# A change to a kernel

A Trainium2 kernel in raw Bass. Each change is traced through the code before it is run; then its result is given, and at the end why.

## The inputs

From the reference program:

~~~python
kernel_name = 'mk_macaron_d1_jaxref_r4_59a0f5'
~~~

The reference program's inputs, by name, type and shape:

~~~text
L0_attn_x: float32 [8, 1024, 256]
L0_attn_W: float32 [256, 256]
L0_attn_k_norm_w: float32 [16]
L0_attn_o_norm_w: float32 [256]
L0_attn_o_norm_b: float32 [256]
L0_attn_eta_raw: float32 [16]
L0_attn_lam_logit: float32 [16]
L0_ffn_wf: float32 [256, 256]
L0_ffn_uf: float32 [256, 256]
L0_ffn_bf: float32 [256]
L0_ffn_wi: float32 [256, 256]
L0_ffn_ui: float32 [256, 256]
L0_ffn_bi: float32 [256]
L0_ffn_wc: float32 [256, 256]
L0_ffn_uc: float32 [256, 256]
L0_ffn_bc: float32 [256]
L0_ffn_wo: float32 [256, 256]
L0_ffn_uo: float32 [256, 256]
L0_ffn_bo: float32 [256]
L0_ffn_in_c: float32 [256]
~~~

## The kernel

This version passes the check below. Parts that the changes do not touch are left out, as marked.

~~~python
from contextlib import ExitStack
import concourse.bass as bass
from concourse import mybir
F32 = mybir.dt.float32
I32 = mybir.dt.int32
ALU = mybir.AluOpType
ACT = mybir.ActivationFunctionType
AX = mybir.AxisListType
P = 128
B, L, D, H = 8, 1024, 256, 16
HD = D // H
KT = D // P
NB = L // P
C = 16
Q = 4
SETS = 4
LS = P // SETS
CHUNKS = L // 32
LN_EPS = 1e-5
RMS_EPS = 1.1920928955078125e-07
MAGIC = float(0x5F3759DF)
WF, WI, WC, WO, WS, UF, UI, UC, UO = range(9)
class Link:
    def __init__(self, eng, sem, base):
        self.eng, self.sem, self.at = eng, sem, base
    def __call__(self, ins):
        ins.then_inc(self.sem, 1)
        self.at = self.at + 1
        return self.at
    def wait(self):
        self.eng.wait_ge(self.sem, self.at)
    def wait_pos(self):
        wait_pos(self.eng, self.sem, self.at)
RSQRT_OPS = 11
LN_OPS = RSQRT_OPS + 1
def rsqrt(eng, link, y, x, a, src, eps, scale, ops):
    for k in ops:
        if k == 0:
            ins = eng.tensor_scalar(x, src, scale, eps, ALU.mult, ALU.add)
        elif k == 1:
            ins = eng.tensor_scalar(y.bitcast(I32), x.bitcast(I32), -0.5, MAGIC, ALU.mult, ALU.add)
        elif k % 3 == 2:
            ins = eng.tensor_tensor(a, y, y, ALU.mult)
        elif k % 3 == 0:
            ins = eng.scalar_tensor_tensor(out=a, in0=a, scalar=-0.5, in1=x, op0=ALU.mult, op1=ALU.mult)
        else:
            ins = eng.scalar_tensor_tensor(out=y, in0=a, scalar=1.5, in1=y, op0=ALU.add, op1=ALU.mult)
        link(ins)
        if k < ops[-1]:
            link.wait()
class LayerNorm:
    def __init__(self, stats, name, sem):
        self.x, self.a, self.rs, self.nm = (stats[:, k, :] for k in range(4))
        self.found, self.applied = sem(f"{name}_found"), sem(f"{name}_applied")
        self.bn_done = sem(f"{name}_bn_done")
    def stats_bn(self, dve, n, src, stats):
        link = Link(dve, self.bn_done, 16 * n)
        for b in range(8):
            link(dve.bn_stats(stats[:, b, 0:6], src[:, b, :]))
    def coefficients_bn(self, dve, n, stats):
        link = Link(dve, self.bn_done, 16 * n + 8)
        link.wait()
        for b in range(8):
            link(dve.bn_aggr(stats[:, b, 6:8], stats[:, b, 0:6]))
        link.wait()
        wait_pos(dve, self.applied, 8 * n)
        link = Link(dve, self.found, n * LN_OPS)
        rsqrt(dve, link, self.rs, self.x, self.a, stats[:, :, 7], LN_EPS, 1.0, range(RSQRT_OPS))
        link.wait()
        link(dve.scalar_tensor_tensor(out=self.nm, in0=stats[:, :, 6], scalar=-1.0, in1=self.rs,
                                      op0=ALU.mult, op1=ALU.mult))
    def apply(self, act, n, dst, src, tiles):
        act.wait_ge(self.found, (n + 1) * LN_OPS)
        for b in tiles:
            act.activation(dst[:, b, :], src[:, b, :], ACT.Identity, bias=self.nm[:, b:b + 1],
                           scale=self.rs[:, b:b + 1]).then_inc(self.applied, 1)
class Block:
    def __init__(self, n):
        self.n, self.p = n, n % 2
        self.real = 0 <= n < NB
        self.reuses = n >= 2
        self.landed = 16 * (n // 2 + 1)
        self.quarters_landed = 4 * self.landed
    def ahead(self, d):
        return Block(self.n + d)
def wait_pos(eng, sem, value):
    if value > 0:
        eng.wait_ge(sem, value)
class Bank:
    def __init__(self, k, ps, sem):
        self.ps, self.full, self.read = ps, sem(f"bank{k}_full"), sem(f"bank{k}_read")
PERIOD = {0: ([(2, "g3")], [(1, "ln2")]),
          1: ([(3, "ta4"), (2, "gt0")], [(2, "gt1"), (3, "ta5"), (2, "inv1"), (1, "apply")]),
          2: ([(1, "lt0"), (3, "ta6")], [(1, "lt1"), (2, "al"), (1, "square"), (2, "inv2")]),
          3: ([(3, "ta7"), (1, "v01")], [(1, "v23"), (2, "inv3"), (1, "sums")]),
          4: ([(2, "tt0")], [(2, "tt1"), (1, "rms"), (1, "key")]),
          5: ([(2, "ta0")], [(1, "keys"), (2, "ta1"), (-1, "ln1")]),
          6: ([(1, "kt0"), (2, "ta2")], [(1, "kt1"), (1, "km0"), (-1, "lc1")]),
          7: ([(1, "g0"), (-1, "ap0")], [(1, "g1"), (1, "km1"), (-1, "ap1")])}
LAST_GRAM, LAST_UNIT = [(1, "g2")], [(2, "ta3")]
GRAMS = ("g0", "g1", "g2", "g3")
UNITS = tuple(f"ta{m}" for m in range(8))
HOPS = 2 * CHUNKS
TILE = 8
SOLO = NB
JOIN = TILE * SOLO
FIRST_HOP = JOIN + 1
SECOND = JOIN + 2 * TILE
AT_POST = TILE
END = SECOND + TILE * NB + 3
def hop_at(i):
    s = i - FIRST_HOP
    return s if 0 <= s < HOPS else None
def pair_of(name):
    return (0, 1) if name.endswith("0") else (2, 3)
def fill_table():
    table, counts, turn, behind_hop, ahead_of_hop = {}, [0] * 8, {}, {}, {}
    last_hop = None
    def put(bank, *key):
        table[key] = (bank, counts[bank])
        counts[bank] += 1
        if bank >= 4:
            behind_hop[key] = last_hop
    def singles(banks, *keys):
        for key in keys:
            k = turn.get(banks, 0)
            put(banks[k % len(banks)], *key)
            turn[banks] = k + 1
    def pairs(banks, *keys):
        for key in keys:
            for par in range(2):
                put(banks[par], *key, par)
    def four(name, n, js=range(4)):
        return [(name, n, j) for j in js]
    def piece(name, n):
        if not 0 <= n < NB:
            return
        if name[:2] in ("gt", "tt", "lt", "kt"):
            singles((4, 5), *four(name[:2], n, pair_of(name)))
        elif name == "al":
            singles((4, 5), ("al", n))
        elif name in ("v01", "v23"):
            singles((4, 5), *four("v", n, (0, 1) if name == "v01" else (2, 3)))
        elif name in GRAMS:
            pairs((6, 7), ("g", n, int(name[1])))
        elif name in UNITS:
            m = int(name[2])
            put(6 + m % 2, "ta", n, m)
    singles((4, 5), *four("fr1", 0))
    for b in range(SOLO):
        for t in range(TILE):
            if t == 0 and b > 0:
                singles((4, 5), *four("fr1", b, (2, 3)))
            for behind, name in PERIOD[t][0]:
                piece(name, b - behind)
            if (b, t) == (0, 4):
                singles((4, 5), ("tab", 0))
            for behind, name in PERIOD[t][1]:
                piece(name, b - behind)
        for behind, name in LAST_GRAM:
            piece(name, b - behind)
        if b + 1 < NB:
            singles((4, 5), *four("fr1", b + 1, (0, 1)))
        for behind, name in LAST_UNIT:
            piece(name, b - behind)
        singles((4, 5), ("ct1", b))
    for i in range(JOIN, END):
# ... lines 168 to 171 left out
        if n < 0:
            for behind, name in PERIOD[t][0]:
                piece(name, b - behind)
        if hop_at(i) is not None:
            last_hop = hop_at(i)
            ahead_of_hop[last_hop] = list(counts)
        if n >= 0:
            for behind, name in PERIOD[t][0]:
                piece(name, b - behind)
        for behind, name in PERIOD[t][1]:
            piece(name, b - behind)
        if t == TILE - 1:
# ... lines 184 to 192 left out
def build(nc, x, weights, cols, rows, lanes, out):
    ctx = ExitStack()
    with ctx:
        def sb(name, shape):
            return ctx.enter_context(nc.sbuf_tensor(name, shape, F32))[:]
        def sem(name):
            return ctx.enter_context(nc.semaphore(name))
        x1_d = nc.dram_tensor("x1_scratch", (NB, P, B, D), F32).ap()
        xs_d = nc.dram_tensor("xs_scratch", (CHUNKS, P, LS * 32), F32).ap()
        kg_d = nc.dram_tensor("kg_scratch", (NB, P, 2 * P * HD), F32).ap()
        e_d = nc.dram_tensor("e_scratch", (2, P, P * HD), F32).ap()
        alpha_d = nc.dram_tensor("alpha_scratch", (NB, P, P), F32).ap()
# ... lines 205 to 226 left out
        alpha_l = sb("alpha_l", [P, P])
        rms = sb("rms", [P, P])
        BD = B * D
        io = sb("ffn_rows", [P, 4 * BD])
        def rows_of(k):
            return io[:, k * BD:(k + 1) * BD].rearrange("p (b d) -> p b d", b=B)
        def cols_of(v):
            return v.rearrange("p (k b c) -> p k b c", k=KT, b=B)
        xn, xt = rows_of(0), [rows_of(2), rows_of(3)]
        xn_flat = io[:, 0:BD]
        gates = [sb(f"gates{q}", [P, 3, D]) for q in range(2)]
# ... lines 238 to 250 left out
        key_rows = sb("key_rows", [P, BD])
# ... lines 252 to 259 left out
        psum = ctx.enter_context(nc.psum_tensor("ps", [P, 8 * 512], F32))[:]
        ps = [psum[:, 512 * k:512 * k + 512] for k in range(8)]
        bank = [Bank(k, ps[k], sem) for k in range(8)]
        FILL, BEHIND_HOP, AHEAD_OF_HOP = fill_table()
        z_done = sem("p2_z_done")
        def refill(pe, *key):
            k, o = FILL[key]
            wait_pos(pe, bank[k].read, o)
            if BEHIND_HOP.get(key) is not None:
                pe.wait_ge(z_done, SETS * min(BEHIND_HOP[key] + 1, HOPS - 1))
            return bank[k]
        def filled(eng, *key):
            k, o = FILL[key]
            eng.wait_ge(bank[k].full, o + 1)
            return bank[k]
        def emptied(eng, *key):
            k, o = FILL[key]
            eng.wait_ge(bank[k].read, o + 1)
        def by_turns(name):
            return [sem(f"{name}{p}") for p in range(2)]
        x_in = by_turns("p1_x_in")
        GATES = [(w, u, j * D + m * P, m) for w, u, j in ((WF, UF, 0), (WI, UI, 1)) for m in range(KT)]
        CAND = [(WC, UC, m * P, m) for m in range(KT)]
        XMM = [(0, w, col, m, k) for w, _, col, m in GATES for k in range(KT)] + \
              [(1, w, col, m, k) for w, _, col, m in CAND for k in range(KT)]
        CMM = [(0, u, col, m, k) for _, u, col, m in GATES for k in range(KT)] + \
              [(1, u, col, m, k) for _, u, col, m in CAND for k in range(KT)]
        NX, FI = len(XMM), len(GATES) * KT
        class Ffn:
            def __init__(self, tag, fr, ct, hs, solo, stats, xnT):
                self.fr, self.ct, self.hs = fr, ct, hs
                self.solo, self.xnT = solo, xnT
                self.ln = LayerNorm(stats, f"{tag}_ln", sem)
                self.fi_full, self.fi_read = sem(f"{tag}_fi_full"), sem(f"{tag}_fi_read")
                self.g_full, self.g_read = sem(f"{tag}_g_full"), sem(f"{tag}_g_read")
                self.products, self.c_done = sem(f"{tag}_fc_ig"), sem(f"{tag}_c_done")
                self.h_full = sem(f"{tag}_h_full")
                self.h_read, self.h_act, self.x_done = sem(f"{tag}_h_read"), sem(f"{tag}_h_act"), sem(f"{tag}_x_done")
            def fi_b(self, b):
                return [ps[0], ps[1]] if b.n < self.solo else [ps[0]]
            def g_b(self, b):
                return [ps[2], ps[3]] if b.n < self.solo else [ps[1]]
            def h_b(self, b):
                return [ps[0], ps[2], ps[1], ps[3]] if b.n < self.solo else [ps[0], ps[1], ps[0], ps[1]]
            def freed(self, b, t):
                return (3, 5)[t] if b.n < self.solo else 5
            def pe_front(self, pe, b, fills):
                for j in fills:
                    r, k = j // 2, j % 2
                    pe.wait_ge(self.ln.applied, 8 * b.n + 4 * r + 4)
                    dst = refill(pe, self.fr, b.n, j)
                    for e in range(4):
                        mm = pe.transpose(dst.ps[:, e * P:(e + 1) * P], xn[:, 4 * r + e, k * P:(k + 1) * P], ident)
                    mm.then_inc(dst.full, 1)
            def act_front(self, act, b, fills):
                for j in fills:
                    r, k = j // 2, j % 2
                    if j in (0, 2):
                        wait_pos(act, self.h_full, 4 * (b.n - len(self.xnT)) + 2 + j)
                    src = filled(act, self.fr, b.n, j)
                    act.copy(self.xnT[b.n % len(self.xnT)][:, k, 4 * r:4 * r + 4, :],
                             src.ps.rearrange("p (r c) -> p r c", r=4)).then_inc(src.read, 1)
            def act_apply(self, act, b, tiles):
                if b.n > 0:
                    filled(act, self.fr, b.n - 1, 3)
                self.ln.apply(act, b.n, xn, xt[b.p], tiles)
            def pe_step(self, pe, b, t, lo=0, hi=2 * NX):
                fi_b, g_b = self.fi_b(b), self.g_b(b)
# ... lines 328 to 330 left out
                for x in range(lo, hi):
# ... lines 332 to 334 left out
                    if x == 0:
# ... lines 336 to 338 left out
                        if t < turns:
                            wait_pos(pe, self.h_read, 5 * (b.n - 1) + self.freed(b, t))
                        else:
                            pe.wait_ge(self.fi_read, 8 * b.n + t - turns + 1)
                    if x == FI and t > 0:
                        wait_pos(pe, self.g_read, 8 * b.n + t - turns + 1)
                    if x == NX:
                        pe.wait_ge(self.c_done, 8 * b.n + t)
                    rhs = self.xnT[b.n % len(self.xnT)][:, k, t, :] if x < NX else cst[:, k * P:(k + 1) * P]
                    mm = pe.matmul(banks[g][:, col:col + P], wt[:, w, k, m * P:(m + 1) * P], rhs,
                                   start=(x in (0, FI)), stop=(k == KT - 1 and (t == 0 or x >= NX)),
                                   skip_group_check=True)
                    last = x + (NX if t == 0 else 0)
                    if last in (NX + FI - 1, 2 * NX - 1):
                        mm.then_inc(full[g], 1)
            def act_step(self, act, b, t, parts=(0, 1)):
                q = t % 2
                fi_b, g_b = self.fi_b(b), self.g_b(b)
                fi, gb = fi_b[t % len(fi_b)], g_b[t % len(g_b)]
                bias = bias0 if t == 0 else colv
                if 0 in parts:
                    act.wait_ge(self.fi_full, 8 * b.n + t + 1)
# ... lines 361 to 373 left out
            def dve_step(self, dve, b, t, parts=(0, 1)):
                q = t % 2
                if 0 in parts:
                    dve.wait_ge(self.fi_read, 8 * b.n + t + 1)
                    if t == 0:
                        for m in range(KT):
                            a = dve.tensor_scalar(fc[:, m * P:(m + 1) * P], gates[q][:, 0, m * P:(m + 1) * P],
                                                  colv[:, 3, m:m + 1], None, ALU.mult)
                    else:
                        dve.wait_ge(self.c_done, 8 * b.n + t)
                        a = dve.tensor_tensor(fc, gates[q][:, 0, :], cst, ALU.mult)
# ... lines 385 to 390 left out
            def pe_cterm(self, pe, b):
                pe.wait_ge(self.c_done, 8 * b.n + 8)
                dst = refill(pe, self.ct, b.n)
                for k in range(KT):
                    mm = pe.matmul(dst.ps[:, 0:D], cst[:, k * P:(k + 1) * P], wt[:, UO, k, :],
                                   start=(k == 0), stop=(k == KT - 1))
                mm.then_inc(dst.full, 1)
            def pe_h(self, pe, b, j):
                if j == 0:
                    pe.wait_ge(self.fi_read, 8 * b.n + 8)
                h_b = self.h_b(b)
                if h_b[j] is self.g_b(b)[-1]:
                    pe.wait_ge(self.g_read, 8 * b.n + 8)
                if j >= 2 and h_b[j] is h_b[j - 2]:
                    pe.wait_ge(self.h_read, 5 * b.n + j)
                for e in range(2):
                    for k in range(KT):
                        mm = pe.matmul(h_b[j][:, e * D:(e + 1) * D], self.xnT[b.n % len(self.xnT)][:, k, 2 * j + e, :], wt[:, WO, k, :],
                                       start=(e == 0 and k == 0), stop=(k == KT - 1), skip_group_check=True)
                mm.then_inc(self.h_full, 1)
            def dve_cterm(self, dve, b):
                src = filled(dve, self.ct, b.n)
                wait_pos(dve, self.h_read, 5 * b.n)
                dve.tensor_tensor(cterm, src.ps[:, 0:D], rowv[:, 0, :], ALU.add).then_inc(src.read, 1)
            def dve_h(self, dve, b, j):
                dve.wait_ge(self.h_full, 4 * b.n + j + 1)
                emptied(dve, self.ct, b.n)
                wait_pos(dve, self.x_done, 4 * b.n + j + 1 - len(self.hs))
                dve.tensor_tensor(self.hs[j % len(self.hs)], self.h_b(b)[j].rearrange("p (e d) -> p e d", e=2),
                                  cterm.unsqueeze(1).to_broadcast([P, 2, D]), ALU.add).then_inc(self.h_read, 2 if j == 0 else 1)
            def act_h(self, act, b, j):
                act.wait_ge(self.h_read, 5 * b.n + j + 2)
                h = self.hs[j % len(self.hs)]
                act.activation(h, h, ACT.Tanh).then_inc(self.h_act, 1)
            def dve_x(self, dve, b, j):
                dve.wait_ge(self.h_act, 4 * b.n + j + 1)
                v = xt[b.p][:, 2 * j:2 * j + 2, :]
                dve.scalar_tensor_tensor(out=v, in0=self.hs[j % len(self.hs)], scalar=0.5, in1=v,
                                         op0=ALU.mult, op1=ALU.add).then_inc(self.x_done, 1)
        ff = Ffn("f1", "fr1", "ct1", hs, SOLO, stats_buf[0], [cols_of(io[:, BD:2 * BD])])
        x_out = by_turns("p1_x_out")
        kg_out, xs_stored, alpha_out = sem("p1_kg_out"), sem("p1_xs_stored"), sem("p1_alpha_out")
        x1_in, o_out = by_turns("p2_x1_in"), by_turns("p2_out")
        ln2 = LayerNorm(stats_buf[1], "p1_ln2", sem)
        sq_done, ms_done, key_done, kg_done, halves, g_half, solved = (
            sem(f"p1_{k}") for k in ("sq_done", "ms_done", "key_done", "kg_done", "halves", "g_half", "solved"))
        KEY_OPS, KG_OPS = 2, 4
        MS_OPS = 1 + RSQRT_OPS
        SOLVE = 2 + 2 * (C - 2)
        xn2 = key_rows.rearrange("p (b d) -> p b d", b=B)
        xn2T = key_cols.rearrange("p (k b c) -> p k b c", k=KT, b=B)
        keyT = key_cols.rearrange("p (g t) -> p g t", t=P)
        keyTm = key_half.rearrange("p (e g t) -> p e g t", e=2, t=P)
        invT = inv_cols.rearrange("p (l w) -> p l w", w=2 * C)
        gram = key_rows.rearrange("p (l i) -> p l i", i=C)
        xs_rows = xs_out.rearrange("p (r t k) -> p r k t", r=2, t=32)
        inv4 = inv.rearrange("p (n j i) -> p n j i", j=C, i=C)
        def by_head(v):
            return v.rearrange("p (g d) -> p g d", d=HD)
        def kv_of(n):
            return kv[n % 2].rearrange("p (l w) -> p l w", w=2 * HD)
        def gram_of(f, par):
            gh, pp = f // 2, f % 2
            v = gram.rearrange("p (g r e) i -> p g r e i", r=4, e=2)
            return v[:, 8 * gh:8 * gh + 8, 2 * pp + par, :, :]
        def fills_of(name):
            return (0, 1) if name.endswith("01") else (2, 3)
        def prep_dve(dve, n, name):
            b = Block(n)
            link = Link(dve, ms_done, n * MS_OPS)
            if name == "ln2":
                dve.wait_ge(ff.x_done, 4 * (n + 1))
                ln2.stats_bn(dve, n, xt[b.p], bn_buf[0])
                ln2.coefficients_bn(dve, n, bn_buf[0])
            elif name == "ln1":
                dve.wait_ge(x_in[b.p], b.quarters_landed)
                ff.ln.stats_bn(dve, n, xt[b.p], bn_buf[3])
            elif name == "lc1":
                ff.ln.coefficients_bn(dve, n, bn_buf[3])
            elif name == "sums":
                dve.wait_ge(sq_done, n + 1)
                wait_pos(dve, key_done, KEY_OPS * n)
                link(dve.tensor_reduce(rms, by_head(key_half), AX.X, ALU.add))
            elif name == "rms":
                dve.wait_ge(ff.x_done, 4 * (n + 1))
                link = Link(dve, ms_done, n * MS_OPS + 1)
                link.wait()
                rsqrt(dve, link, rms, rms_x, rms_a, rms, RMS_EPS, 1.0 / HD, range(RSQRT_OPS))
            elif name == "key":
                dve.wait_ge(ms_done, (n + 1) * MS_OPS)
                filled(dve, "lt", n, 3)
                dve.wait_ge(sq_done, n + 1)
                dve.tensor_tensor(by_head(key_rows), by_head(key_rows), rms.unsqueeze(2).to_broadcast([P, P, HD]), ALU.mult).then_inc(key_done, 1)
            elif name == "keys":
                dve.wait_ge(key_done, KEY_OPS * n + 1)
                if n >= 2:
                    filled(dve, "ta", n - 2, 6)
                    filled(dve, "ta", n - 2, 7)
                dve.tensor_tensor(kv_of(n).rearrange("p (b h) w -> p b h w", h=H)[:, :, :, 0:HD], key_rows.rearrange("p (b h d) -> p b h d", h=H, d=HD),
                                  lam_tok.unsqueeze(1).unsqueeze(3).to_broadcast([P, B, H, HD]), ALU.mult).then_inc(key_done, 1)
            elif name in ("km0", "km1"):
                gh = int(name[2])
                emptied(dve, "kt", n, 2)
                emptied(dve, "kt", n, 3)
                if gh == 0:
                    dve.wait_ge(ms_done, n * MS_OPS + 1)
                else:
                    filled(dve, "g", n, 1, 0)
                    filled(dve, "g", n, 1, 1)
                for e in range(2):
                    dve.tensor_scalar(keyTm[:, e, :, :], keyT[:, 8 * gh:8 * gh + 8, :], w_mask[:, e:e + 1], None, ALU.mult).then_inc(halves, 1)
            elif name in GRAMS:
                f = int(name[1])
                for par in range(2):
                    dve.wait_ge(g_half, 8 * n + 2 * f + par + 1)
                    src = filled(dve, "g", n, f, par)
                    dve.scalar_tensor_tensor(out=gram_of(f, par),
                                             in0=src.ps.rearrange("p (g e i) -> p g e i", e=2, i=2 * C)[:, :, :, C:2 * C],
                                             scalar=mask[:, 1:2], in1=gram_of(f, par),
                                             op0=ALU.mult, op1=ALU.add).then_inc(src.read, 1)
        def prep_pool(pool, n, name):
            if name == "keys":
                wait_pos(pool, kg_out, 64 * n)
                pool.wait_ge(key_done, KEY_OPS * n + 1)
                for r in range(KG_OPS):
                    pool.tensor_tensor(kg_rows.rearrange("p (b h w) -> p b h w", h=H, w=2 * HD)[:, 2 * r:2 * r + 2, :, 0:HD],
                                       key_rows.rearrange("p (b h d) -> p b h d", h=H, d=HD)[:, 2 * r:2 * r + 2, :, :],
                                       g_tok.unsqueeze(1).unsqueeze(3).to_broadcast([P, 2, H, HD]), ALU.mult).then_inc(kg_done, 1)
        def prep_pe(pe, n, name):
            if name in ("lt0", "lt1"):
                if name == "lt0":
                    pe.wait_ge(ln2.applied, 8 * n + 4)
                else:
                    pe.wait_ge(ln2.applied, 8 * n + 8)
                for j in pair_of(name):
                    r, k = j // 2, j % 2
                    dst = refill(pe, "lt", n, j)
                    for e in range(4):
                        mm = pe.transpose(dst.ps[:, e * P:(e + 1) * P], xn2[:, 4 * r + e, k * P:(k + 1) * P], ident)
                    mm.then_inc(dst.full, 1)
            elif name in ("v01", "v23"):
                for j in fills_of(name):
                    if j == 0:
                        emptied(pe, "lt", n, 2)
                        emptied(pe, "lt", n, 3)
                    dst = refill(pe, "v", n, j)
                    for e in range(2):
                        for k in range(KT):
                            mm = pe.matmul(dst.ps[:, e * D:(e + 1) * D], xn2T[:, k, 2 * j + e, :], wt[:, WS, k, :],
                                           start=(e == 0 and k == 0), stop=(k == KT - 1), skip_group_check=True)
                    mm.then_inc(dst.full, 1)
            elif name in ("kt0", "kt1"):
                if name == "kt0":
                    pe.wait_ge(key_done, KEY_OPS * n + 1)
                for j in pair_of(name):
                    dst = refill(pe, "kt", n, j)
                    for e in range(4):
                        mm = pe.transpose(dst.ps[:, e * P:(e + 1) * P], key_rows[:, (4 * j + e) * P:(4 * j + e + 1) * P], ident)
                    mm.then_inc(dst.full, 1)
            elif name in GRAMS:
                gram_pe(pe, n, int(name[1]))
        def gram_pe(pe, n, f):
            gh, pp = f // 2, f % 2
            pe.wait_ge(halves, 4 * n + 2 * gh + 2)
            dst = [refill(pe, "g", n, f, par) for par in range(2)]
            mm = [None, None]
            for g in range(8):
                for q in range(Q):
                    for par in range(2):
                        row = slice(32 * (2 * pp + par), 32 * (2 * pp + par) + 32)
                        tok = slice(32 * q, 32 * q + 32)
                        mm[par] = pe.matmul(dst[par].ps[tok, 64 * g:64 * g + 64].rearrange("p (e i) -> p e i", e=2),
                                            keyT[row, 8 * gh + g, tok], keyTm[row, :, g, tok],
                                            start=True, stop=True, skip_group_check=True)
            for par in range(2):
                mm[par].then_inc(dst[par].full, 1)
        def prep_act(act, n, name):
            b = Block(n)
            if name == "apply":
                if n > 0:
                    filled(act, "gt", n - 1, 3)
                ln2.apply(act, n, xn2, xt[b.p], range(8))
            elif name in ("ap0", "ap1"):
                ff.act_apply(act, b, range(4 * int(name[2]), 4 * int(name[2]) + 4))
            elif name in ("lt0", "lt1"):
                for j in pair_of(name):
                    r, k = j // 2, j % 2
                    src = filled(act, "lt", n, j)
                    act.copy(xn2T[:, k, 4 * r:4 * r + 4, :], src.ps.rearrange("p (r c) -> p r c", r=4)).then_inc(src.read, 1)
            elif name == "square":
                act.activation(key_half, key_rows, ACT.Square).then_inc(sq_done, 1)
            elif name in ("v01", "v23"):
                for j in fills_of(name):
                    src = filled(act, "v", n, j)
                    if j == 0 and n >= 2:
                        filled(act, "ta", n - 2, 6)
                        filled(act, "ta", n - 2, 7)
                    act.copy(kv_of(n)[:, 32 * j:32 * j + 32, HD:2 * HD], by_head(src.ps)).then_inc(src.read, 1)
            elif name in ("kt0", "kt1"):
                for j in pair_of(name):
                    src = filled(act, "kt", n, j)
                    act.copy(keyT[:, 4 * j:4 * j + 4, :], src.ps.rearrange("p (g t) -> p g t", t=P)).then_inc(src.read, 1)
            elif name in GRAMS:
                f = int(name[1])
                if f == 0:
                    act.wait_ge(key_done, KEY_OPS * (n + 1))
                    act.wait_ge(kg_done, KG_OPS * (n + 1))
                for par in range(2):
                    src = filled(act, "g", n, f, par)
                    act.activation(gram_of(f, par), src.ps.rearrange("p (g e i) -> p g e i", e=2, i=2 * C)[:, :, :, 0:C],
                                   ACT.Copy, scale=mask[:, 0:1]).then_inc(g_half, 1)
        INV = {"inv1": range(C - 2, 10, -1), "inv2": range(10, 4, -1), "inv3": range(4, 0, -1)}
        def diagonal(v):
            return v.rearrange("p n j i -> p n (j i)")[:, :, 0:C * C:C + 1]
        def invT_of(a, j):
            return invT.rearrange("p l w -> p w l")[:, C * a + 4 * j:C * a + 4 * j + 4, :]
        def xs_of(m):
            kh, par = m // 2 % 2, m % 2
            return xs_rows[:, par, 16 * kh:16 * kh + 16, :]
        def solve_dve(dve, n, name):
            base = n * SOLVE
            if name in ("gt0", "gt1"):
                for j in pair_of(name):
                    src = filled(dve, "gt", n, j)
                    dve.tensor_tensor(inv.rearrange("p (n j i) -> p i n j", j=C, i=C)[:, 4 * j:4 * j + 4, :, :],
                                      src.ps.rearrange("p (i n j) -> p i n j", i=4, j=C),
                                      mt.rearrange("p j i -> p i j")[:, 4 * j:4 * j + 4, :].unsqueeze(2).to_broadcast([P, 4, 8, C]),
                                      ALU.mult).then_inc(src.read, 1)
            if name == "gt1":
                link = Link(dve, solved, base)
                emptied(dve, "gt", n, 2)
                emptied(dve, "gt", n, 3)
                link(dve.tensor_scalar(alpha_l.rearrange("p (n i) -> p n i", i=C), diagonal(inv4), sc[:, 3:4], 1.0, ALU.mult, ALU.add))
                link.wait()
                link(dve.memset(diagonal(inv4), 1.0))
            for m in INV.get(name, ()):
                link = Link(dve, solved, base + 2 + 2 * (C - 2 - m))
                w = C - 1 - m
                v = prod[:, 0:8 * m * w].rearrange("p (n j i) -> p n j i", n=8, i=w)
                link.wait()
                link(dve.tensor_tensor(v, inv4[:, :, 0:m, m:m + 1].to_broadcast([P, 8, m, w]),
                                       inv4[:, :, m:m + 1, m + 1:C].to_broadcast([P, 8, m, w]), ALU.mult))
                link.wait()
                link(dve.tensor_tensor(inv4[:, :, 0:m, m + 1:C], inv4[:, :, 0:m, m + 1:C], v, ALU.add))
            if name in ("tt0", "tt1"):
                if n > 0:
                    filled(dve, "ta", n - 1, 6)
                    filled(dve, "ta", n - 1, 7)
                for j in pair_of(name)[1:]:
                    src = filled(dve, "tt", n, j)
                    for a in range(2):
                        ins = dve.tensor_scalar(invT_of(a, j), src.ps.rearrange("p (i l) -> p i l", i=4), mask[:, a:a + 1], None, ALU.mult)
                    ins.then_inc(src.read, 1)
            if name in UNITS and int(name[2]) % 2 == 1:
                m = int(name[2])
                src = filled(dve, "ta", n, m)
                wait_pos(dve, xs_stored, 32 * (2 * n + m // 4))
                dve.tensor_scalar(xs_of(m), src.ps.rearrange("p (k t) -> p k t", t=32), w_x, None, ALU.mult).then_inc(src.read, 1)
        def solve_act(act, n, name):
            if name == "al":
                src = filled(act, "al", n)
                wait_pos(act, alpha_out, 16 * n)
                act.copy(alpha[:, 2, :], src.ps[:, 0:P]).then_inc(src.read, 1)
            if name in ("tt0", "tt1"):
                if n > 0:
                    filled(act, "ta", n - 1, 6)
# ... lines 657 to 667 left out
        def solve_pe(pe, n, name):
            if name in ("gt0", "gt1"):
                emptied(pe, "g", n, 3, 0)
                emptied(pe, "g", n, 3, 1)
                v = gram.rearrange("p l i -> p i l")
                for j in pair_of(name):
# ... lines 674 to 676 left out
                    mm.then_inc(dst.full, 1)
            if name == "al":
                pe.wait_ge(solved, n * SOLVE + 1)
                dst = refill(pe, "al", n)
                pe.transpose(dst.ps[:, 0:P], alpha_l, ident).then_inc(dst.full, 1)
            if name in ("tt0", "tt1"):
                pe.wait_ge(solved, (n + 1) * SOLVE)
                v = inv.rearrange("p (t i) -> p i t", i=C)
# ... lines 685 to 707 left out
        def blocks(count):
            return [Block(i) for i in range(count)]
        def pieces(eng, b, names, prep, solve):
            for behind, name in names:
                if 0 <= b.n - behind < NB:
                    prep(eng, b.n - behind, name)
                    solve(eng, b.n - behind, name)
        def nothing(eng, n, name):
            return None
        def store_x1(sp, b, quarters):
            for j in quarters:
                sp.wait_ge(ff.x_done, 4 * b.n + j + 1)
                sp.dma_start(x1_d[b.n][:, 2 * j:2 * j + 2, :], xt[b.p][:, 2 * j:2 * j + 2, :]).then_inc(x_out[b.p], 16)
        def load_x(sp, b, quarters):
            for j in quarters:
                sp.wait_ge(ln2.applied, 8 * (b.n - 2) + 2 * j + 2)
                sp.wait_ge(x_out[b.p], b.ahead(-2).quarters_landed)
                sp.dma_start(xt[b.p][:, 2 * j:2 * j + 2, :], x_v[b.n][:, 2 * j:2 * j + 2, :]).then_inc(x_in[b.p], 16)
        def store_kg(sp, b, quarters):
            for j in quarters:
                part = slice(j * 2 * BD // 4, (j + 1) * 2 * BD // 4)
                sp.wait_ge(kg_done, KG_OPS * b.n + j + 1)
                sp.dma_start(kg_d[b.n][:, part], kg_rows[:, part]).then_inc(kg_out, 16)
        def store_alpha(sp, b):
            emptied(sp, "al", b.n)
            sp.dma_start(alpha_d[b.n], alpha[:, 2, :]).then_inc(alpha_out, 16)
        def store_xs(sp, b, qp):
            for m in range(4 * qp, 4 * qp + 4):
                emptied(sp, "ta", b.n, m)
            for r in range(2):
                sp.dma_start(xs_d[Q * b.n + 2 * qp + r], xs_out[:, r * C * LS * 2:(r + 1) * C * LS * 2]).then_inc(xs_stored, 16)
        def transfers(sp, b, t):
# ... lines 740 to 746 left out
            if t == 2 and prep.real and not prep.ahead(2).real:
                sp.wait_ge(ln2.applied, 8 * (prep.n + 1))
                sp.wait_ge(x_out[prep.p], prep.quarters_landed)
                sp.dma_start(xt[prep.p], x1_d[prep.n + 2 - NB]).then_inc(x1_in[prep.p], 16)
            if t == 3 and solve.real:
                store_alpha(sp, solve)
            if t in (6, 7) and prep.real:
                store_kg(sp, prep, (2 * t - 12, 2 * t - 11))
        def first_sp(sp):
            for b in blocks(SOLO):
                for t in range(TILE):
                    wait_pos(sp, ff.c_done, 8 * b.n + t)
                    transfers(sp, b, t)
        def first_dve(dve):
            for b in blocks(SOLO):
                for t in range(8):
                    pieces(dve, b, PERIOD[t][0], prep_dve, solve_dve)
                    ff.dve_step(dve, b, t)
                    if b.n == 0:
                        tables_dve(dve, t)
                    if t == 0 and b.ahead(-1).real:
                        for j in (2, 3):
                            ff.dve_x(dve, b.ahead(-1), j)
                    pieces(dve, b, PERIOD[t][1], prep_dve, solve_dve)
                pieces(dve, b, LAST_GRAM + LAST_UNIT, prep_dve, solve_dve)
                ff.dve_cterm(dve, b)
# ... lines 773 to 778 left out
        def first_pool(pool):
            for b in blocks(SOLO):
                for t in range(8):
                    pieces(pool, b, PERIOD[t][1], prep_pool, nothing)
        def first_pe(pe):
            for b in blocks(SOLO):
                for t in range(8):
                    ff.pe_step(pe, b, t, 0, NX)
                    if t == 0 and b.n > 0:
                        ff.pe_front(pe, b, (2, 3))
                    pieces(pe, b, PERIOD[t][0], prep_pe, solve_pe)
                    ff.pe_step(pe, b, t, NX, 2 * NX)
                    if (b.n, t) == (0, 4):
                        tables_pe(pe)
                    pieces(pe, b, PERIOD[t][1], prep_pe, solve_pe)
                ff.pe_h(pe, b, 0)
                pieces(pe, b, LAST_GRAM, prep_pe, solve_pe)
# ... lines 796 to 802 left out
        def first_act(act):
            for b in blocks(SOLO):
                for t in range(8):
                    if t == 0 and b.n > 0:
                        ff.act_front(act, b, (2, 3))
                    pieces(act, b, PERIOD[t][0], prep_act, solve_act)
                    ff.act_step(act, b, t)
                    if t == 0 and b.n > 0:
                        for j in (2, 3):
                            ff.act_h(act, b.ahead(-1), j)
                    pieces(act, b, PERIOD[t][1], prep_act, solve_act)
                pieces(act, b, LAST_GRAM, prep_act, solve_act)
                if b.ahead(1).real:
# ... lines 816 to 823 left out
        E_BANK = ps[3]
        S_BANKS = psum[:, 4 * 512:8 * 512].rearrange("p (k w) -> p k w", w=SETS * HD)
        POST_OPS = 3 * B
# ... lines 827 to 832 left out
        def load_xs(sp, s):
            j, a = divmod(s, 2)
            wait_pos(sp, ks_full, s - 1)
            sp.wait_ge(xs_stored, 32 * (j // 2 + 1))
            sp.dma_start(xsb[:, 2 * C * LS * a:2 * C * LS * a + C * LS], xs_d[j][:, C * LS * a:C * LS * (a + 1)]).then_inc(xs_in[a], 16)
        def load_kg(sp, s):
            j, a = divmod(s, 2)
            n, q = j // Q, j % Q
            wait_pos(sp, kte_full, s - 1)
            sp.wait_ge(kg_out, 64 * (n + 1))
            tok = 32 * q + C * a
            for g in range(Q):
                sp.dma_start(kgb[32 * g + C * a:32 * g + C * a + C, a, :],
                             kg_d[n][tok:tok + C, 8 * P * g:8 * P * (g + 1)]).then_inc(kg_in[a], 16)
# ... lines 847 to 873 left out
        def hop_act(act, s):
            j, a = divmod(s, 2)
            act.wait_ge(ks_full, s + 1)
            wait_pos(act, aligned[a], 16 * Q * j)
            act.copy(es[a], E_BANK).then_inc(e_done, 1)
        def state_of(v, c):
            return v[32 * c:32 * c + HD, :, HD * c:HD * c + HD]
        def by_act(s):
            return range(2, SETS)
        def state_act(act, s):
            if s == HOPS - 1:
                return
            act.wait_ge(kte_full, s + 1)
            for c in by_act(s):
                act.copy(state_of(zbd, c), state_of(S_BANKS, c)).then_inc(z_done, 1)
        def state_dve(dve, s):
            if s == HOPS - 1 or len(by_act(s)) == SETS:
                return
            dve.wait_ge(kte_full, s + 1)
            for c in range(SETS):
                if c not in by_act(s):
                    dve.tensor_copy(state_of(zbd, c), state_of(S_BANKS, c)).then_inc(z_done, 1)
        def hop_sp(sp, s):
            j, a = divmod(s, 2)
            n, q = j // Q, j % Q
            if q == 0 and a == 0:
                wait_pos(sp, y_in, 16 * (n - 1))
            sp.wait_ge(e_done, s + 1)
            for g in range(Q):
                tok = slice(32 * q + C * a, 32 * q + C * a + C)
                sp.dma_start(e_d[n % 2, tok, 4 * P * g:4 * P * (g + 1)],
                             es[a][32 * g + C * a:32 * g + C * a + C, :]).then_inc(aligned[a], 16)
        def post_of(i):
            n, u = divmod(i - FIRST_HOP - AT_POST, TILE)
            return (Block(n), u) if 0 <= n < NB else (None, None)
        def post_dve(dve, i):
            b, u = post_of(i)
# ... lines 911 to 913 left out
            if u == 1:
# ... lines 915 to 921 left out
                ln3.stats_bn(dve, n, xn, bn_buf[1])
            elif u == 2:
                ln3.coefficients_bn(dve, n, bn_buf[1])
            elif u == 5:
                dve.wait_ge(post_done, POST_OPS * (n + 1))
                fg.ln.stats_bn(dve, n, xt[b.p], bn_buf[2])
                fg.ln.coefficients_bn(dve, n, bn_buf[2])
        def post_act(act, i, half):
            b, u = post_of(i)
            if b is None:
                return
            tiles = range(4 * half, 4 * half + 4)
            if u == 3:
                ln3.apply(act, b.n, xn, xn, tiles)
            elif u == 6:
                fg.ln.apply(act, b.n, xn, xt[b.p], tiles)
        def post_pool(pool, i):
            b, u = post_of(i)
# ... lines 940 to 942 left out
            if u == 2:
                pool.wait_ge(x1_in[p], b.landed)
                for r in range(8):
                    pool.tensor_tensor(xt[p][:, r, :], xt[p][:, r, :], rowv[:, 2, :], ALU.add).then_inc(post_done, 1)
            if u == 3:
                for r in range(8):
                    pool.wait_ge(ln3.applied, 8 * n + r + 1)
                    pool.tensor_tensor(xn[:, r, :], xn[:, r, :], rowv[:, 1, :], ALU.mult).then_inc(post_done, 1)
                    pool.wait_ge(post_done, POST_OPS * n + 8 + 2 * r + 1)
                    pool.tensor_tensor(xt[p][:, r, :], xt[p][:, r, :], xn[:, r, :], ALU.add).then_inc(post_done, 1)
        def step_of(i):
            b, t = divmod(i - SECOND, TILE)
            return (Block(b), t) if 0 <= b < NB else (None, t)
        def ending(i):
            b, t = divmod(i - SECOND, TILE)
            return Block(b - 1) if t == 0 and 1 <= b <= NB else None
        def starting(i):
            b, t = step_of(i + 1)
            return b if b is not None and t == 0 else None
        def period_of(i, part):
            b, t = divmod(i, TILE)
            return Block(b), PERIOD[t][part]
        def second_pe(pe):
            for i in range(JOIN, END):
# ... lines 967 to 977 left out
                if b is None:
                    pieces(pe, *period_of(i, 0), prep_pe, solve_pe)
                else:
                    fg.pe_step(pe, b, t, *((0, NX) if t == 0 else (NX, NX + FI)))
                    if t == 0:
                        fg.pe_front(pe, b, (3,))
                if s is not None:
                    hop_update_pe(pe, s)
                if b is not None:
# ... lines 987 to 991 left out
                    if t < 7:
                        fg.pe_step(pe, b, t + 1, FI, NX)
                    else:
                        fg.pe_h(pe, b, 0)
                pieces(pe, *period_of(i, 1), prep_pe, solve_pe)
# ... lines 997 to 1005 left out
        def second_act(act):
            for i in range(JOIN, END):
# ... lines 1008 to 1013 left out
                if b is None:
                    pieces(act, *period_of(i, 0), prep_act, solve_act)
                else:
                    if t == 0:
                        fg.act_front(act, b, (2,))
# ... lines 1019 to 1044 left out
        def second_dve(dve):
            for i in range(JOIN, END):
# ... lines 1047 to 1054 left out
                if b is not None:
                    fg.dve_step(dve, b, t, (0,))
                else:
                    pieces(dve, *period_of(i, 0), prep_dve, solve_dve)
                if s is not None:
# ... lines 1060 to 1078 left out
        def second_pool(pool):
            for i in range(JOIN, END):
                post_pool(pool, i)
                pieces(pool, *period_of(i, 1), prep_pool, nothing)
        def second_sp(sp):
# ... lines 1084 to 1086 left out
            for i in range(JOIN, END):
# ... lines 1088 to 1090 left out
                if u == 0:
# ... lines 1092 to 1094 left out
                    if n == 0:
                        filled(sp, "fr1", NB - 1, 3)
                    else:
                        filled(sp, "fr2", n - 1, 3)
                    sp.dma_start(xn_flat, e_d[n % 2]).then_inc(y_in, 16)
# ... lines 1100 to 1109 left out
                if t == 1 and n >= 0:
                    sp.wait_ge(fg.x_done, 4 * (n + 1))
                    sp.dma_start(out_v[n], xt[n % 2]).then_inc(o_out[n % 2], 16)
                if t == 2 and n >= 0 and n + 2 < NB:
                    sp.wait_ge(o_out[n % 2], Block(n).landed)
                    sp.dma_start(xt[n % 2], x1_d[n + 2]).then_inc(x1_in[n % 2], 16)
            for p in range(2):
                sp.wait_ge(o_out[p], 16 * (NB // 2))
# ... lines 1118 to 1120 left out
        def tables_dve(dve, t):
            if t == 0:
# ... lines 1123 to 1138 left out
                link(dve.memset(mt, 0.0))
            elif t == 1:
                link = Link(dve, cs, TAB_OPS)
                link.wait()
# ... lines 1143 to 1171 left out
                for a in range(2):
                    link(dve.tensor_copy(kgb[:, a, :].rearrange("p (l w) -> p l w", w=2 * HD)[:, :, 0:HD],
                                         unit[1 - a].unsqueeze(1).to_broadcast([P, LS, HD])))
            elif t == 4:
                link = Link(dve, cs, TAB_OPS + C + 18)
                src = filled(dve, "tab", 0)
# ... lines 1178 to 1190 left out
        TAB_OPS = 1 + 4 + 2 * (C - 1) + 4
        sc8 = sb("sc8", [P, 8])
        def tables_pe(pe):
            dst = refill(pe, "tab", 0)
            pe.wait_ge(cs, TAB_OPS)
            for k in range(3):
                mm = pe.transpose(dst.ps[:, k * P:(k + 1) * P], spread3[k], ident)
            mm.then_inc(dst.full, 1)
        with nc.Block() as block:
            @block.sync
            def _(sp):
                for p in range(2):
                    for j in range(4):
                        sp.dma_start(xt[p][:, 2 * j:2 * j + 2, :], x_v[p][:, 2 * j:2 * j + 2, :]).then_inc(x_in[p], 16)
                sp.dma_start(colv[:], cols).then_inc(v_in, 16)
                sp.dma_start(lanev[:], lanes).then_inc(v_in, 16)
                sp.dma_start(rowv[:], rows.rearrange("(o r) d -> o r d", o=1).to_broadcast([P, 4, D])).then_inc(v_in, 16)
                for w in range(9):
                    sp.dma_start(wt[:, w], weights[w].rearrange("(k p) m -> p k m", p=P)).then_inc(w_in, 16)
            @block.gpsimd
            def _(pool):
                nc.gpsimd.memset(ident[:], 0.0).then_inc(id_z, 1)
                pool.wait_ge(id_z, 1)
                nc.gpsimd.affine_select(out=ident[:], in_=ident[:], compare_op=ALU.not_equal, fill=1.0, base=0,
                                        pattern=[[-1, P]], channel_multiplier=1).then_inc(id_d, 1)
            @block.scalar
            def _(act):
                act.wait_ge(v_in, 48)
                nc.scalar.activation(sc[:, 0:1], lanev[:, 0:1], ACT.Sigmoid).then_inc(ca, 1)
                nc.scalar.activation(sc[:, 1:2], lanev[:, 1:2], ACT.Tanh).then_inc(ca, 1)
                ff.act_apply(act, Block(0), range(8))
                ff.act_front(act, Block(0), range(4))
            @block.tensor
            def _(pe):
                pe.wait_ge(w_in, 16 * 9)
                pe.wait_ge(v_in, 48)
                for g, u in enumerate((UF, UI, UC)):
                    for m in range(KT):
                        for k in range(KT):
                            mm = pe.matmul(ps[0][:, g * KT + m:g * KT + m + 1], wt[:, u, k, m * P:(m + 1) * P],
                                           colv[:, 3, k:k + 1], start=(k == 0), stop=(k == KT - 1))
                mm.then_inc(cu, 1)
                pe.wait_ge(id_d, 1)
                ff.pe_front(pe, Block(0), range(4))
            @block.vector
            def _(dve):
                dve.wait_ge(ca, 2)
                prep_dve(dve, 0, "ln1")
                prep_dve(dve, 0, "lc1")
                dve.wait_ge(cu, 1)
                dve.tensor_tensor(bias0[:], ps[0][:, 0:3 * KT].rearrange("p (g m) -> p g m", m=KT),
                                  colv[:, 0:3, :], ALU.add).then_inc(cs, 1)
        with nc.Block() as block:
            @block.sync
            def _(sp):
                first_sp(sp)
                second_sp(sp)
            @block.vector
            def _(dve):
                first_dve(dve)
                second_dve(dve)
            @block.gpsimd
            def _(pool):
                first_pool(pool)
                second_pool(pool)
            @block.scalar
            def _(act):
                first_act(act)
                second_act(act)
            @block.tensor
            def _(pe):
                first_pe(pe)
                second_pe(pe)
def kernel(**a):
# ... lines 1265 to 1270 left out
    arrays = {
# ... lines 1272 to 1275 left out
        "rows": np.ascontiguousarray(np.stack([g[f + "bo"], g["L0_attn_o_norm_w"], g["L0_attn_o_norm_b"],
                                               np.tile(g["L0_attn_k_norm_w"], H)])),
        "lanes": np.ascontiguousarray(np.stack([np.tile(g["L0_attn_lam_logit"], B),
                                                np.tile(g["L0_attn_eta_raw"], B)]).T),
    }
    nc = bacc.Bacc("TRN2", target_bir_lowering=False, num_devices=1)
    args = [nc.dram_tensor(k, v.shape, mybir.dt.from_np(v.dtype), kind="ExternalInput").ap()
            for k, v in arrays.items()]
    out = nc.dram_tensor("out_0", (B, L, D), F32, kind="ExternalOutput").ap()
# ... lines 1285 to 1288 left out
~~~

## The check

Each version is built for the chip and then run in the instruction-level simulator with its race detector on. The run must end, and the outputs must be finite and agree with the reference within bounds. A version can fail by a data race, a semaphore race, a deadlock, NaN or inf, wrong values, a read of memory that it has not written, or a refusal by the build. The simulator fills memory that was never written with NaN and refuses most reads of bytes that still belong to an earlier tile. The race detector takes semaphore waits and drains, with what follows from them, as order. Queue order serves between TensorE's matmuls and transposes, except in the row-tile case below; on another engine it does not order a compute instruction's write after an earlier compute instruction's read, whatever the distance. It also counts as data races, when nothing orders them, two engines on one PSUM bank and 32-partition quadrant, reads included; two matmuls from different row tiles of one tiling mode into one bank and quadrant; and two Pool instructions in which different Q7 cores both read or both write the same 16 partitions, the cores being counted from each operand's start partition. A wait on an engine's compute instruction covers its earlier compute instructions. Most reads of SBUF or PSUM bytes last written under another tensor's name are refused, padding included.

## Change 1, to the kernel above

~~~diff
--- before.py
+++ after.py
@@ -89,14 +89,14 @@
 class Bank:
     def __init__(self, k, ps, sem):
         self.ps, self.full, self.read = ps, sem(f"bank{k}_full"), sem(f"bank{k}_read")
-PERIOD = {0: ([(2, "g3")], [(1, "ln2")]),
-          1: ([(3, "ta4"), (2, "gt0")], [(2, "gt1"), (3, "ta5"), (2, "inv1"), (1, "apply")]),
-          2: ([(1, "lt0"), (3, "ta6")], [(1, "lt1"), (2, "al"), (1, "square"), (2, "inv2")]),
-          3: ([(3, "ta7"), (1, "v01")], [(1, "v23"), (2, "inv3"), (1, "sums")]),
-          4: ([(2, "tt0")], [(2, "tt1"), (1, "rms"), (1, "key")]),
-          5: ([(2, "ta0")], [(1, "keys"), (2, "ta1"), (-1, "ln1")]),
-          6: ([(1, "kt0"), (2, "ta2")], [(1, "kt1"), (1, "km0"), (-1, "lc1")]),
-          7: ([(1, "g0"), (-1, "ap0")], [(1, "g1"), (1, "km1"), (-1, "ap1")])}
+PERIOD = {0: ([(2, "g3")], [(2, "gt0"), (1, "ln2")]),
+          1: ([(3, "ta4")], [(2, "gt1"), (1, "lc2"), (3, "ta5"), (1, "apa")]),
+          2: ([(2, "inv1"), (3, "ta6"), (1, "apb")], [(1, "lt0"), (2, "al"), (1, "square"), (2, "inv2")]),
+          3: ([(1, "lt1"), (3, "ta7")], [(1, "v01"), (1, "sums"), (2, "inv3")]),
+          4: ([(1, "v23")], [(2, "tt0"), (1, "rms"), (1, "key")]),
+          5: ([(2, "tt1"), (-1, "ln1")], [(1, "keys"), (2, "ta0")]),
+          6: ([(1, "kt0"), (2, "ta1"), (-1, "lc1")], [(1, "kt1"), (2, "ta2"), (1, "km0"), (-1, "ap0")]),
+          7: ([(1, "g0"), (-1, "ap1")], [(1, "g1"), (1, "km1")])}
 LAST_GRAM, LAST_UNIT = [(1, "g2")], [(2, "ta3")]
 GRAMS = ("g0", "g1", "g2", "g3")
 UNITS = tuple(f"ta{m}" for m in range(8))
@@ -461,6 +461,7 @@
             if name == "ln2":
                 dve.wait_ge(ff.x_done, 4 * (n + 1))
                 ln2.stats_bn(dve, n, xt[b.p], bn_buf[0])
+            elif name == "lc2":
                 ln2.coefficients_bn(dve, n, bn_buf[0])
             elif name == "ln1":
                 dve.wait_ge(x_in[b.p], b.quarters_landed)
@@ -566,10 +567,10 @@
                 mm[par].then_inc(dst[par].full, 1)
         def prep_act(act, n, name):
             b = Block(n)
-            if name == "apply":
+            if name in ("apa", "apb"):
                 if n > 0:
                     filled(act, "gt", n - 1, 3)
-                ln2.apply(act, n, xn2, xt[b.p], range(8))
+                ln2.apply(act, n, xn2, xt[b.p], range(4) if name == "apa" else range(4, 8))
             elif name in ("ap0", "ap1"):
                 ff.act_apply(act, b, range(4 * int(name[2]), 4 * int(name[2]) + 4))
             elif name in ("lt0", "lt1"):
@@ -578,6 +579,7 @@
                     src = filled(act, "lt", n, j)
                     act.copy(xn2T[:, k, 4 * r:4 * r + 4, :], src.ps.rearrange("p (r c) -> p r c", r=4)).then_inc(src.read, 1)
             elif name == "square":
+                act.wait_ge(ln2.applied, 8 * (n + 1))
                 act.activation(key_half, key_rows, ACT.Square).then_inc(sq_done, 1)
             elif name in ("v01", "v23"):
                 for j in fills_of(name):
~~~

### Trace

1. Hunks.
 - PERIOD: gt0 goes from 1[0] to 0[1], inv1 from 1[1] to 2[0]. lt0 goes to 2[1], lt1 to 3[0], v01 to 3[1], v23 to 4[0]. tt0 goes to 4[1], tt1 to 5[0], ta0 to 5[1], ta1 to 6[0], ta2 to 6[1]. ln1 goes to 5[0], lc1 to 6[0], ap0 to 6[1], ap1 to 7[0]; sums now precedes inv3. Banks 4 to 7 are touched through FILL.
 - prep_dve: ln2 keeps `stats_bn`; the coefficients move to lc2 at 1[1] (bn_buf[0], bn_done, found).
 - prep_act: apply becomes apa (tiles 0-3) at 1[1] and apb (tiles 4-7) at 2[0], writing xn2, that is key_rows.
 - square gains `act.wait_ge(ln2.applied, 8 * (n + 1))`.

2. Does FILL still match PE order? fill_table walks the same PERIOD lists, so the counts move with PE. At b=0, t=4, "tab" lies between the two lists in both places. `refill` waits for `bank[k].read` to reach o, so reads of a bank by ACT and DVE increment serially and `emptied` stays exact.

3. bn statistics. For n=0, b=1: ln2 gives bn_done 8; lc2 builds a Link at 16·0+8, waits, aggregates to 16, waits, then runs 12 found ops. For n=3 the values are 56 and 64. lc2 follows ln2 on DVE with no other user of ln2.bn_done, and rs/nm are rewritten only after `wait_pos(dve, self.applied, 8 * n)`. bn_aggr does overwrite column 6, read by the previous nm op without a DVE wait after it. In between, sums waited sq_done, which follows the ACT apply that waited on found.

4. apa/apb over gram. gram(n-1) shares key_rows. Both halves run `filled(act, "gt", n - 1, 3)`, and PE gt waits `emptied(pe, "g", n, 3, 0)` and par 1, so the DVE gram writes and PE reads precede the overwrite. At b=4, n=3: gt1 of block 2 is PE's 1[1] piece and apa follows in the same slot, with no dependence back from gt1. DVE's gt1 comes before lc2, so apa waits on both in an acyclic order.

5. lt split. lt0 waits applied 8n+4 and reads r=0 tiles only; at n=3 that is 28, given by apa. lt1 waits 32, given by apb at 2[0], one list before lt0. ACT consumes lt0, al, square, lt1 in the order PE fills lt0, al, lt1. v01's `emptied(pe, "lt", n, 2)` and 3 need ACT's lt1 in 3[0], which precedes 3[1].

6. Can square read key_rows too early? It now precedes lt1, whose fill used to supply the order after all applies. The added wait at 8(n+1) covers both halves. Its write to key_half must follow gram reads of n-1: ACT ran `filled(act, "g", n, f, par)` for g3 at 0[0]. The later key op writes key_rows after `filled(dve, "lt", n, 3)` and sq_done.

7. key_cols. lt copies overwrite keyT(n-1) after ACT waited for g3. kt copies overwrite xn2T after filled "kt", and those transposes follow v23 on PE; PSUM writes land in TensorE issue order, as the Trainium skill's PSUM page states. v23 at 4[0] still precedes kt0 at 6[0].

8. Solve chain. gt0 in 0[1] writes inv; the tt reads of the previous block were covered by DVE's `filled(dve, "tt", n, j)` with j=3. gt1 then gives solved base+1 and base+2; inv1 starts with m=14 at base+2 and runs 4 values, inv2 6, inv3 4: 2+28=30=SOLVE. tt0 at 4[1] waits (n+1)·30, all issued by 3[1]. Where `prod` is laid is left out; each use of it is still linked.

9. ta units. The order per bank stays 0..7. tt0 of n waits ta6 and ta7 of n-1, at 2[0] and 3[0], before 4[1]. ta0 follows tt1 by half a slot; its PE waits are left out. Even units' ACT code is also left out. On ACT ta6 now precedes apb: does SP wait on apb before satisfying ta6? The printed odd-unit threshold 32·(2n+1) is the same for m=4..7, and ta4 already preceded apply, so that edge is not new on the printed lines.

10. ln1 before dve_step(5). It waits `x_in` for block b+1. load_x waits applied up to 8(n-2)+8, reached at 2[0], and x_out. SP also waits `ff.c_done, 8 * b.n + t`; the t at which load_x is called lies in the missing lines of transfers. A call at t of 5 or less needs only dve_step(4) and is safe; t=6 would stall. Printed facts: the matching x1 load after ln2 is at t == 2. No printed line places load_x late, so no cycle is shown.

11. lc1 and ap0/ap1. lc1 at 6[0] waits bn_done, filled by ln1 in 5[0]; ap0 at 6[1] waits found. Writing xn needs the transposes of the current block done: `filled(act, self.fr, b.n - 1, 3)` closes that. PE's front for b+1 waits applied. At b=7 the -1 pieces are outside NB.

12. sums and rms. sums writes rms after `key_done, KEY_OPS * n`; rms waits ms_done +1, key waits the full 12. inv3 between them uses solved. km0's key_half write waits on sums, and DVE has already waited for the g3 fills of n-1.

13. Second phase. For b=8 and 9, [0] lists run before the hop's update, [1] after; BEHIND_HOP is recomputed in that order. Fills in [1] need z_done of the hop; the old [1] already held ACT pieces (lt1, v23, kt1) and DVE pieces (gt1, tt1) with that dependence, and gt0, lt0, v01 and tt0 join the same pattern. apb at i=JOIN+2 waits lc2 from JOIN+1. The exact order around hops is partly left out. From b=10 only ta4 to ta7 of n=7 remain, in unchanged slots.

14. SP reuse of xt: load_x and the x1 loads wait on applied counts per tile, so the later apb merely delays them; store_kg and store_alpha thresholds follow unmoved pieces.

15. Weighing: no race, count error or cycle appears on the printed lines. The riskiest new access is square's read of all key_rows ahead of lt1, closed by the added applied wait. The residual doubt is load_x's hidden slot against the earlier ln1. The forecast is a pass.

Verdict before the run: it passes the check (chance of passing: 82 in 100).

### Result

The version passed the check. It also gave the right result on a Trainium2 chip.

## Why change 1 passed

A near version failed with a data race:

~~~text
RaceCondition: Single-core race (core 0)
READ(key_rows) without proper synchronization with prior op WRITE(key_rows) which is Activation instruction #95, but this READ is only synchronized with Activation instructions through #94.
Prior Instruction I-6327 : ACT Activation wait:S[p1_ln2_found]>=12 out=[dt.float32@key_rows_set+1024:[[2048, 128], [1, 256]]] in=[dt.float32@ffn_rows_set+5120:[[8192, 128], [1, 256]], dt.float32@ln_stats1_set+28:[[32, 128], [1, 1]], dt.float32@ln_stats1_set+20:[[32, 128], [1, 1]], 0] func=ActivationFunctionType.Identity  update:S[p1_ln2_applied]++1
[cut]
~~~

From that version to this one:

~~~diff
--- before.py
+++ after.py
@@ -580,4 +580,5 @@
                     act.copy(xn2T[:, k, 4 * r:4 * r + 4, :], src.ps.rearrange("p (r c) -> p r c", r=4)).then_inc(src.read, 1)
             elif name == "square":
+                act.wait_ge(ln2.applied, 8 * (n + 1))
                 act.activation(key_half, key_rows, ACT.Square).then_inc(sq_done, 1)
             elif name in ("v01", "v23"):
~~~

The place most likely to break is the ScalarE square. It reads all of `key_rows`, which `ln2.apply` wrote on the same engine. In the passing kernel both `lt0` and `lt1` came before it. Their ACT `filled` waits followed PE transposes that had waited for `8 * n + 4` and `8 * n + 8`, so all eight tiles were covered. The change puts `lt1` at 3[0], after `square` at 2[1], and splits the apply, so only the `lt0` chain stands before the square, and it covers tiles 0 to 3.

The near version shows this gap. The write in its message is at `key_rows_set+1024`. Counted in elements, 1024/256 is tile 4, and `ffn_rows_set+5120` is `xt[0]` at 4096 plus 1024, also tile 4. That is the first tile of `apb` for n=0. The read, likely the square, was synchronized through #94, likely tile 3.

The only differing line, `act.wait_ge(ln2.applied, 8 * (n + 1))`, waits for all eight increments and closes it. The deciding rule comes from the message: issue order on ScalarE alone does not order this read after the write.

The trace in hindsight. The forecast was right. Step 6 decided it: it saw that `lt1` no longer stands before `square` and closed the read with the added wait.

Step 14 is false in "wait on applied counts per tile": `load_x` waits `2 * j + 2`, two tiles at a time, and the x1 load waits `8 * (prep.n + 1)`, all eight. Its conclusion stands. Step 13 leaves `ta0` and `ta2` off its list of pieces moved to [1].

The recounts hold: 56 and 64 in step 3, 28 and 32 in step 5, 30 in step 8.

Steps 8, 9, 10 and 13 rested partly on left-out lines. The pass settles step 10's doubt for this program: the hidden `load_x` slot makes no stall with the earlier `ln1`.

To carry over. When a reordering splits a producer or moves a consumer past the piece whose wait used to cover it, recount which tiles the remaining waits cover, even when writer and reader share the ScalarE queue.
